# A change to a kernel

A Trainium2 kernel in raw Bass. Each change is traced through the code before it is run; then its result is given, and at the end why.

## The inputs

From the reference program:

~~~python
kernel_name = 'mk_conv_preact_d4_conv_nchw64_r2_c9aec5'
~~~

The reference program's inputs, by name, type and shape:

~~~text
x: float32 [4, 32, 96, 96]
L0_conv_w_qkv: float32 [96, 32]
L0_conv_rel_h: float32 [1, 14, 1, 4]
L0_conv_rel_w: float32 [1, 1, 14, 4]
L1_conv_W_ih: float32 [512, 32]
L1_conv_W_hh: float32 [512, 128]
L1_conv_b_ih: float32 [512]
L1_conv_b_hh: float32 [512]
L1_conv_W_lin: float32 [32, 128]
L1_conv_b_lin: float32 [32]
L2_conv_p_w: float32 [18, 32, 3, 3]
L2_conv_p_b: float32 [18]
L2_conv_m_w: float32 [9, 32, 3, 3]
L2_conv_m_b: float32 [9]
L2_conv_conv_w: float32 [32, 32, 3, 3]
L3_conv_M: float32 [8, 8]
~~~

## The kernel

This version passes the check below. Parts that the changes do not touch are left out, as marked.

~~~python
import itertools
from contextlib import ExitStack
import concourse.bass as bass
from concourse import mybir
F32 = mybir.dt.float32
BF16 = mybir.dt.bfloat16
I32 = mybir.dt.int32
U32 = mybir.dt.uint32
ALU = mybir.AluOpType
ACT = mybir.ActivationFunctionType
AX = mybir.AxisListType
P = 128
B, C, H, W = 4, 32, 96, 96
J = 4
R = H // J
HALO = 3
XR = R + 2 * HALO
GN_EPS = 1e-5
BLOCK = 8
# ... lines 20 to 22 left out
NB = 6
# ... lines 24 to 30 left out
NT = R // BLOCK
NG = 2 * NT
# ... lines 33 to 38 left out
HID = 128
CHUNKS = ((0, 8), (8, 24), (24, 48), (48, 96))
CHUNK = max(b - a for a, b in CHUNKS)
LIN = 8
GATE_OF = (1, 2, 0, 3)
BOTH_GATE_OF = (2, 0, 1, 3)
WARM = 4
HIST = 16
NTAP = 9
PADW = W + 2
NOFF = 2 * NTAP
NOUT = NOFF + NTAP
# ... lines 51 to 57 stand in the diff
CHUNK_OF = [(p, sum(rows[:m]), rows[m]) for p, rows in enumerate(OFFSET_ROWS) for m in range(len(rows))]
CHUNKS_UPTO = [sum(len(rows) for rows in OFFSET_ROWS[:p]) for p in range(B + 1)]
UNITS = R * NCOL
UNIT_AT = [(n, u) for n, (_, _, rows) in enumerate(CHUNK_OF) for u in range(rows * NCOL)]
GUNITS = NCOL
NGRP = UNITS // GUNITS
GN = GUNITS * BLK
ADDS = 2
NADD = NGRP // ADDS
# ... lines 67 to 75 stand in the diff
FIRST = 4
HALVES = ((0, FIRST), (FIRST, NPAIR))
USES = ((("q", 0), ("o", 0), ("o", 1)), (("k", 0), ("k", 1)), (("v", 0), ("v", 1)), (("v", 2),))
def use_at(G, b, s):
    if s >= len(USES[b]):
        return None
    kind, i = USES[b][s]
    of = {"q": G + 2, "k": G + 2, "v": G + 1, "o": G - 1}[kind]
    return (kind, of, i) if 0 <= of < NG else None
# ... lines 85 to 102 left out
MISC = misc_order()
NM = len(MISC)
MISC_NUMBER = {use: n for n, use in enumerate(MISC)}
def prep_points(p):
    return TABLE_POINTS + 2 * len(OFFSET_ROWS[p])
def due_parts():
    stages = [(6 + 3 * NU + W + prep_points(0), 0)]
    for p in range(1, B):
        stages += [(6 + 3 * NU, ATTENDED[p]), (W, STEPPED[p]), (prep_points(p), PREPARED[p])]
    stages += [(NT + 1, SHARED[0]), (NT + 1, SHARED[1]), (REST[0], SHARED[1] + REST[0]), (NT + 1, SHARED[2]),
               (REST[1] - FLUSH, B * UNITS), (FLUSH, B * UNITS)]
# ... lines 114 to 118 left out
def first_point(due, units):
    return next(i for i, n in enumerate(due) if n >= PARTS * units)
def convolution_points(due):
    convolve_at, add_at = [], []
    for k in range(B * NGRP):
# ... lines 124 to 131 left out
TABLE_POINTS = 4
# ... lines 133 to 136 left out
SHARED = (213, 216, 230)
REST = (10, 58 + FLUSH)
DUE = due_parts()
CONVOLVE_AT, ADD_AT = convolution_points(DUE)
def network(nc, x_in, l0, l1, l2, l3, out):
    w_q, w_k, w_v, rel, head_mask, head_rows, ones_rows = l0
# ... lines 143 to 149 stand in the diff
    ctx = ExitStack()
    with ctx:
        def sb(name, shape, dt=F32, where=ctx):
            return where.enter_context(nc.sbuf_tensor(name, shape, dt))
        def sem(name):
            return ctx.enter_context(nc.semaphore(name))
        x = sb("x", [P, B, XR, W])
# ... lines 157 to 181 left out
        conv_stats = sb("conv_stats", [P, B, 6 * NADD])
        index = sb("index", [P, SLOTS2, CH, NTAP], I32)
        weight = sb("weight", [P, SLOTS2, CH, NTAP, 4])
# ... lines 185 to 201 left out
            kst = sb("kst", [P, KR, 2, NB, KEYS], BF16, where=a0)
# ... lines 203 to 209 left out
        with ExitStack() as a1:
            xs = sb("xs", [P, J, W, R], BF16, where=a1)
            xn = sb("xn", [P, CHUNK, R], where=a1)
            part = sb("part", [P, 3, CHUNK, R], BF16, where=a1)
            sig = sb("sig", [HID, 3, W], where=a1)
            gc = sb("gc", [HID, 2, W], where=a1)
            prod = sb("prod", [HID, 2, W], where=a1)
            tcell = sb("tcell", [HID, W], where=a1)
            hist = sb("hist", [HID, HIST, W], where=a1)
            ones = sb("ones", [96, 2 * W], BF16, where=a1)
# ... lines 220 to 227 stand in the diff
            raw = sb("raw", [P, CH, BLK], where=a2)
            pos = sb("pos", [P, CH, NOFF], where=a2)
            posi = sb("posi", [P, CH, NOFF], I32, where=a2)
            flo = sb("flo", [P, CH, NOFF], where=a2)
            gt = sb("gt", [P, CH, NOFF], where=a2)
            frac = sb("frac", [P, CH, NOFF], where=a2)
            rest = sb("rest", [P, CH, NOFF], where=a2)
            mask = sb("mask", [P, CH, NTAP], where=a2)
            mx0 = sb("mx0", [P, CH, NTAP], where=a2)
            mx1 = sb("mx1", [P, CH, NTAP], where=a2)
# ... lines 238 to 256 left out
        lin_ps = [bank[5 if p == 0 else 7][:, 0:LIN * R] for p in range(B)]
        turn_ps = bank[1:5]
# ... lines 259 to 261 left out
        x_loaded = [[sem(f"x_loaded{p}{i}") for i in range(3)] for p in range(B)]
# ... lines 263 to 282 left out
        ones_in = sem("ones_in")
# ... lines 284 to 331 left out
        hid_done = sem("hid_done")
        lin_done = sem("lin_done")
        lin_added = sem("lin_added")
        halo_in = sem("halo_in")
        base_in = sem("base_in")
        taps_in = sem("taps_in")
# ... lines 338 to 345 stand in the diff
        raw_done = sem("raw_done")
        mask_done = sem("mask_done")
        chain = sem("chain")
        index_ready = sem("index_ready")
        gathered = [sem(f"gathered{i}") for i in range(RING)]
# ... lines 351 to 363 left out
        MATH = 21
# ... lines 365 to 367 left out
        def wait(eng, s, value):
            if value > 0:
                eng.wait_ge(s, value)
        def windows_of(strip_rows):
            (part, parts), (row, rows), (col, _) = strip_rows.ap
            return bass.AP(strip_rows.tensor, strip_rows.offset, [[part, parts], [BLOCK * col, NB], [row, rows], [col, WIN]])
        def image(p):
            return x[:, p, HALO:HALO + R, :]
        block = ctx.enter_context(nc.Block())
        @block.sync
        def _(sp):
            def load_x(p):
                for i in range(3):
                    rows = slice((0, 11, 19)[i], (11, 19, XR)[i])
                    sp.dma_start(x[:, p, rows, :], x_in[p, :, rows, :]).then_inc(x_loaded[p][i], 16)
            def store_k(p, G, i):
                GG = NG * p + G
                sp.wait_ge(*((k_cast, 2 * GG + i + 1) if i < 2 else (k_split, GG + 1)))
                terms = K_TERMS[i]
                sp.dma_start(k_parts[G % 2, :, terms, :],
                             kp[:, i].rearrange("p b n -> p (b n)").unsqueeze(1).to_broadcast(
                                 [P, terms.stop - terms.start, NB * KEYS])).then_inc(parts_stored[G % 2], 16)
            def store_q(p, G):
                sp.wait_ge(q_split, NG * p + G + 1)
                for terms in K_TERMS:
                    sp.dma_start(q_parts[G % 2, :, terms, :],
                                 qp[:, 0:terms.stop - terms.start].rearrange("p i b s q -> p i (b s q)")).then_inc(parts_stored[G % 2], 16)
            def stacks_free(p, G):
                for j in range(KR):
                    wait(sp, stacked[j], 32 * (NG * p + G - 1))
            def load_stack(p, U):
                G, j = U // J, U % J
                sp.wait_ge(parts_stored[G % 2], 16 * STORES * (NG // 2 * p + G // 2 + 1))
                wait(sp, st_done, NB * (NU * p + U - KR + 1))
                for stack, parts in ((kst[0:ROWS, j].rearrange("p a k n -> p a (k n)"), k_parts),
                                     (qst[0:ROWS, j].rearrange("p a k s q -> p a (k s q)"), q_parts)):
                    sp.dma_start(stack, parts[G % 2, C * j:C * (j + 1)].rearrange("(g r) t n -> (r t) g n", r=2 * D)).then_inc(
                        stacked[j], 16)
            def place_maxima(p, U):
                sp.wait_ge(m_split, 2 * (NU * p + U + 1))
                for i in range(2):
# ... lines 409 to 414 stand in the diff
                    for i in range(3):
                        store_k(p, G, i)
                    store_q(p, G)
                    if G == 0:
                        for U in range(KR):
                            load_stack(p, U)
# ... lines 421 to 436 left out
            def sequence_parts(p):
                sp.wait_ge(x_added, 2 * NG * (p + 1))
                for dst, src in ((whh[:, :], w_hh), (wlin[:, :], w_lin)):
                    sp.dma_start(dst, src).then_inc(steps_in, 16)
                for k, (first, last) in enumerate(CHUNKS):
                    n = len(CHUNKS) * p + k
                    sp.wait_ge(part_ready, n + 1)
                    sp.dma_start(x_parts[:, :, first:last, :], part[:, :, 0:last - first, :]).then_inc(parts_out, 16)
                    sp.wait_ge(parts_out, 16 * (n + 1))
                    for row, piece in enumerate((0, 1, 2, 0)):
                        sp.dma_start(xs[C * row:C * (row + 1), :, first:last, :].rearrange("c j t f -> c j (t f)"),
                                     x_parts[:, piece, first:last, :].rearrange("(j c) t f -> c j (t f)", j=J)).then_inc(xs_in[k], 16)
# ... lines 449 to 463 stand in the diff
                    sp.dma_start(out[p, :, BS * r:BS * (r + 1), :], image(p)[:, BS * r:BS * (r + 1), :]).then_inc(out_stored, 16)
            load_x(0)
            for dst, src in ((wih, w_ih), (bias_a[0:96], b_ih), (bias_b[0:96], b_hh), (ml, m_left), (mr, m_right), (same, same_block)):
                sp.dma_start(dst, src).then_inc(temps_in, 16)
            for dst, src in ((hrows[:, :, :, :, :].rearrange("p b k s c -> p (b k s c)"), head_rows),
                             (blin[:, :], b_lin), (wout[:, :, :].rearrange("p t o -> p (t o)"), out_w), (obias[:, :], out_bias)):
                sp.dma_start(dst, src).then_inc(later_in, 16)
            sp.wait_ge(quart_in, 16)
            sp.wait_ge(consts_in, 16 * 6)
            for p in range(1, B):
                load_x(p)
            for p in range(B):
# ... lines 476 to 478 left out
            for p in range(B):
                store_rows(p)
            sp.wait_ge(out_stored, 16 * NT * B)
        @block.gpsimd
        def _(pool):
            n = 0
            def then(ins):
                nonlocal n
                ins.then_inc(pool_step, 1)
                n += 1
                pool.wait_ge(pool_step, n)
# ... lines 490 to 492 left out
            then(pool.tensor_copy(wb[:, :], wih))
            then(pool.tensor_tensor(wih, wih, wb[:, :], ALU.subtract))
            then(pool.tensor_copy(wa[0:96, :], wb[0:96, :]))
            then(pool.tensor_copy(wb[:, :], wih))
            then(pool.tensor_copy(wa[96:128, :], wb[96:128, :]))
            then(pool.tensor_tensor(wih, wih, wb[:, :], ALU.subtract))
            then(pool.tensor_copy(wb[0:32, :], wih[0:32, :]))
            then(pool.memset(wb[96:128, :], 0.0))
            then(pool.tensor_tensor(bias_a[0:96], bias_a[0:96], bias_b[0:96], ALU.add))
            then(pool.tensor_copy(bw[0:96, :], bias_a[0:96]))
            then(pool.tensor_tensor(bias_a[0:96], bias_a[0:96], bw[0:96, :], ALU.subtract))
            then(pool.tensor_copy(bw[32:64, :], bias_a[32:64]))
            then(pool.tensor_copy(bw[64:96, :], bias_a[64:96]))
            then(pool.tensor_tensor(bias_a[64:96], bias_a[64:96], bw[64:96, :], ALU.subtract))
            then(pool.tensor_copy(bw[64:96, :], bias_a[64:96]))
            then(pool.tensor_tensor(kron[:, :], ml, mr, ALU.mult))
            then(pool.tensor_tensor(kron[:, :], kron[:, :], same, ALU.mult))
            pool.sem_inc(weights_ready, 1)
            for p in range(B):
                pool.wait_ge(tab_stored, 16 * len(TSTORES) * (p + 1))
                for u in range(UNITS):
# ... lines 514 to 517 left out
                    wait(pool, reduced, uu - RING + 1)
                    pool.sem_inc(pool_passed, 1)
                    for n in range(NTAP):
                        at = index[:, chunk % SLOTS2, i, n:n + 1].bitcast(U32)
                        pool.indirect_dma_start(
                            out=got[:, uu % RING, n, :], out_offset=None, in_=tables[p],
                            in_offset=bass.IndirectOffsetOnAxis(ap=at, axis=0)).then_inc(gathered[uu % RING], 16)
        @block.scalar
        def _(act):
# ... lines 527 to 539 left out
            def attention(p):
                def windows(G):
# ... lines 542 to 546 left out
                    act.activation(xwin[:, :, :].rearrange("p b (i j) -> p b i j", j=WIN), windows_of(strip[:, G % 2]),
                                   ACT.Copy).then_inc(win_ready, 1)
                def read_q(G):
                    GG = NG * p + G
                    act.wait_ge(misc_done, NM * p + MISC_NUMBER["q", G, 0] + 1)
                    wait(act, q_split, GG)
                    for slot in range(2):
                        act.activation(q32[:, :, slot, :].rearrange("p k (i j) -> p k i j", j=BLOCK),
                                       misc_ps[:, 0:NB * QS].rearrange("p (i k j) -> p k i j", k=NB, j=BLOCK),
                                       ACT.Copy, scale=hmask[:, slot:slot + 1]).then_inc(q32_ready, 1)
                def cast_q(G, i):
                    GG = NG * p + G
                    if i == 0:
                        wait(act, parts_stored[(GG - 1) % 2], 16 * STORES * ((GG - 1) // 2 + 1))
# ... lines 561 to 563 left out
                    act.activation(qp[:, i], q32[:, :, :, :], ACT.Copy).then_inc(q_cast, 1)
                def cast_k(G, i):
                    GG = NG * p + G
                    if i == 0:
                        wait(act, parts_stored[(GG - 1) % 2], 16 * STORES * ((GG - 1) // 2 + 1))
# ... lines 569 to 571 left out
                    act.activation(kp[:, i], k32[:, :, :], ACT.Copy).then_inc(k_cast, 1)
                def read_v(G, i):
# ... lines 574 to 576 left out
                    act.activation(v[:, G % 2, 4 * i:4 * i + 4, :, :, 0:D].rearrange("p t b h d -> p t (b h) d"),
                                   misc_ps[0:HKEYS, :].rearrange("p (t m d) -> p t m d", t=4, d=D), ACT.Copy).then_inc(v_ready, 1)
                def read_o(G, i):
                    GG = NG * p + G
                    act.wait_ge(misc_done, NM * p + MISC_NUMBER["o", G, i] + 1)
                    wait(act, x_added, 2 * (GG - 1) + i + 1)
                    rows = last_ps[i] if G == NG - 1 else misc_ps
                    act.activation(sums_in[:, i].rearrange("p k n -> p (k n)"), rows[:, 0:NB * QS], ACT.Copy).then_inc(sums_in_done, 1)
                def exps(U, blk):
                    n = NB * (NU * p + U) + blk
                    act.wait_ge(st_done, n + 1)
                    wait(act, pv_done, n - PSLOTS + 1)
# ... lines 589 to 593 left out
                act.activation(v[:, :, :, :, :, D:D + 1].rearrange("p l t b h d -> p (l t b h) d"),
                               ident[0:HKEYS, 0:1].unsqueeze(1).to_broadcast([HKEYS, 2 * NB * 2 * J * HEADS, 1]), ACT.Copy,
# ... lines 596 to 634 left out
            def lstm(p):
                def cast_part(k, i):
# ... lines 637 to 642 left out
                    act.activation(part[:, i, 0:T], xn[:, 0:T], ACT.Copy).then_inc(part_cast, 1)
# ... lines 644 to 669 left out
                    act.wait_ge(cell_done, tt + 1)
                    act.activation(tcell[:, :], gc[:, 1, :], ACT.Tanh).then_inc(tanh_done, 1)
                    for k, at in ((2, 2), (3, 10)):
                        if t in (at, at + 2):
                            cast_part(k, (t - at) // 2)
            def prepare(p):
# ... lines 676 to 690 stand in the diff
                    for half in range(2):
                        act.wait_ge(off_done, 2 * n + half + 1)
                        act.activation(ot[:, cols * half:cols * (half + 1)], off_ps[half][:, 0:cols], ACT.Identity,
                                       bias=obias[:, 0:1]).then_inc(off_out, 1)
                def masks(n):
                    N = CHUNK_OF[n][2] * NCOL
                    act.wait_ge(raw_done, n + 1)
                    wait(act, chain, MATH * n)
                    act.activation(mask[:, 0:N, :], raw[:, 0:N, NOFF:NOUT], ACT.Sigmoid).then_inc(mask_done, 1)
# ... lines 700 to 714 stand in the diff
                def normed(r):
                    n = NT * p + r
                    wait(act, row_turned, n - 1)
                    rows = x[:, p, HALO + BS * r:HALO + BS * (r + 1), :].rearrange("p h (c w) -> p c h w", w=PAIR)
                    act.activation(xr[:, r % 2].rearrange("p c (h w) -> p c h w", w=PAIR), rows, ACT.Identity,
                                   bias=shift[:, p % 2, 3:4], scale=rstd[:, p % 2, 3:4]).then_inc(row_normed, 1)
                def evacuate(r):
                    n = NT * p + r
                    act.wait_ge(row_turned, n + 1)
                    wait(act, row_multiplied, n - 1)
                    for i, (a, b) in enumerate(HALVES):
                        act.activation(xt[:, r % 2, a:b, :], t_ps[i][:, 0:P * (b - a)].rearrange("p (c n) -> p c n", n=P),
                                       ACT.Copy).then_inc(turned_out, 1)
                normalise()
                act.wait_ge(tab_stored, 16 * len(TSTORES) * B)
# ... lines 730 to 733 left out
            for p in range(B):
# ... lines 735 to 737 left out
            for p in range(B):
                transform(p)
        @block.vector
        def _(dve):
# ... lines 742 to 746 left out
            def combine(p, kind, records):
# ... lines 748 to 751 left out
                of = conv_stats[:, p, 0:6 * records] if kind == 3 else stats[:, par, kind, 0:6 * records]
                dve.bn_aggr(mv[:, :], of).then_inc(gn_aggr, 1)
                dve.wait_ge(gn_mean, i + 1)
                dve.tensor_copy(mean[:, par, kind:kind + 1], mean_ps).then_inc(gn_step, 1)
                dve.wait_ge(gn_step, 3 * i + 1)
                dve.tensor_tensor(dev[:, :], mv[:, 0:1], mean[:, par, kind:kind + 1], ALU.subtract).then_inc(gn_step, 1)
                dve.wait_ge(gn_step, 3 * i + 2)
                dve.scalar_tensor_tensor(out=var[:, :], in0=dev[:, :], scalar=dev[:, 0:1], in1=mv[:, 1:2],
                                         op0=ALU.mult, op1=ALU.add).then_inc(gn_dev, 1)
                dve.wait_ge(gn_std, i + 1)
                dve.reciprocal(rstd[:, par, kind:kind + 1], std[:, :]).then_inc(gn_step, 1)
                dve.wait_ge(gn_step, 3 * i + 3)
                dve.scalar_tensor_tensor(out=shift[:, par, kind:kind + 1], in0=mean[:, par, kind:kind + 1], scalar=-1.0,
                                         in1=rstd[:, par, kind:kind + 1], op0=ALU.mult, op1=ALU.mult).then_inc(gn_ready, 1)
                gn_count += 1
                dve.wait_ge(gn_ready, gn_count)
            def record(p, kind, k, pixels):
                nonlocal records_made
                to = conv_stats[:, p, 6 * k:6 * k + 6] if kind == 3 else stats[:, p % 2, kind, 6 * k:6 * k + 6]
                dve.bn_stats(to, pixels).then_inc(stats_done, 1)
                records_made += 1
            def weigh(uu):
                slot, (chunk, at) = uu % RING, UNIT_AT[uu]
                if uu % GUNITS == 0:
                    wait(dve, weighted, 2 * uu)
                    dve.tensor_copy(weight_ps, weight[:, chunk % SLOTS2, at:at + GUNITS].rearrange("p u n k -> p (u n k)")).then_inc(
# ... lines 778 to 783 left out
                dve.tensor_tensor(corners, corners, w[:, :, 0:3].unsqueeze(3).to_broadcast([P, NTAP, 3, C]), ALU.mult).then_inc(weighted, 1)
                wait(dve, reduced, uu)
                dve.tensor_tensor(sum_ps, got[:, slot, :, 3 * C:4 * C], w[:, :, 3:4].to_broadcast([P, NTAP, C]), ALU.mult).then_inc(weighted, 1)
            def add_corners(uu):
                slot = uu % RING
                dve.wait_ge(weighted, 2 * uu + 2)
                dve.tensor_tensor(sum_ps, sum_ps, got[:, slot, :, 2 * C:3 * C], ALU.add).then_inc(corners_added, 1)
                dve.wait_ge(corners_added, 2 * uu + 1)
                dve.tensor_tensor(sum_ps, sum_ps, got[:, slot, :, C:2 * C], ALU.add).then_inc(corners_added, 1)
            def turn(uu):
                k, i = uu // GUNITS, uu % GUNITS
                dve.wait_ge(corners_added, 2 * uu + 2)
                wait(dve, samp_turned, uu)
                dve.tensor_tensor(samp[:, :, :], sum_ps, got[:, uu % RING, :, 0:C], ALU.add).then_inc(reduced, 1)
                dve.wait_ge(reduced, uu + 1)
                if i == 0:
                    wait(dve, convolved, k - 1)
                dve.transpose(turned[:, k % 2, :, BLK * i:BLK * (i + 1)], samp[:, :, :]).then_inc(samp_turned, 1)
            def add_rows(n):
                p, k = n // NADD, n % NADD
                dve.wait_ge(convolved, ADDS * (n + 1))
                rows = image(p)[:, ADDS * k:ADDS * (k + 1), :].rearrange("p h w -> p (h w)")
                dve.tensor_tensor(rows, out_ps[n % 2], rows, ALU.add).then_inc(rows_added, 1)
                dve.wait_ge(rows_added, n + 1)
                record(p, 3, k, rows)
            def point():
                nonlocal point_count, parts_done, adds_done
                i = point_count
                point_count += 1
                while parts_done < DUE[i]:
                    if parts_done % PARTS == 0:
                        weigh(parts_done // PARTS)
                    elif parts_done % PARTS == 1:
                        add_corners(parts_done // PARTS)
                    else:
                        turn(parts_done // PARTS)
                    parts_done += 1
                while adds_done < B * NADD and ADD_AT[adds_done] <= i:
                    add_rows(adds_done)
                    adds_done += 1
            def points(n):
                for i in range(n):
                    point()
            def attention(p):
                def load_strip(G):
# ... lines 829 to 837 left out
                    dve.tensor_scalar(strip[:, G % 2, :, to], x[:, p, BLOCK * t:BLOCK * t + WIN, of], rstd[:, p % 2, 0:1],
                                      shift[:, p % 2, 0:1], ALU.mult, ALU.add).then_inc(strip_ready, 1)
                def read_k(G, i):
                    GG = NG * p + G
                    dve.wait_ge(misc_done, NM * p + MISC_NUMBER["k", G, i] + 1)
                    if i == 0:
                        wait(dve, k_split, GG)
                    half = slice(HKEYS * i, HKEYS * (i + 1))
                    dve.tensor_tensor(k32[:, :, half].rearrange("p b (i j) -> p b i j", j=WIN),
                                      windows_of(misc_ps[:, 0:HWIN * SCOLS].rearrange("p (i j) -> p i j", j=SCOLS)),
                                      relb[:, half].rearrange("p (i j) -> p i j", j=WIN).unsqueeze(1).to_broadcast([P, NB, HWIN, WIN]),
                                      ALU.add).then_inc(k32_ready, 1)
# ... lines 850 to 870 left out
                def split_max(U):
# ... lines 872 to 876 left out
                    dve.tensor_scalar(mparts[:, U % 2, 0, :], src, -1.0, None, ALU.mult).then_inc(m_split, 1)
                    dve.wait_ge(m_split, 2 * UU + 1)
                    dve.scalar_tensor_tensor(out=mparts[:, U % 2, 1, :], in0=src, scalar=-1.0, in1=mparts[:, U % 2, 0, :],
                                             op0=ALU.mult, op1=ALU.subtract).then_inc(m_split, 1)
# ... lines 881 to 888 left out
                def add_attention(G, i):
# ... lines 890 to 893 left out
                    dve.tensor_tensor(sums_in[:, i, 0, :], sums_in[:, i, 0, :], sums_in[:, i, 1, :], ALU.mult).then_inc(quot_done, 1)
                    dve.wait_ge(quot_done, n + 1)
                    top = BLOCK * (G // 2)
                    rows = image(p)[:, top:top + BLOCK, NB * BLOCK * (G % 2):NB * BLOCK * (G % 2 + 1)].rearrange(
                        "p i (t b j) -> p t b i j", b=2, j=BLOCK)[:, :, i]
                    dve.tensor_tensor(rows, sums_in[:, i, 0, :].rearrange("p (t i j) -> p t i j", i=BLOCK, j=BLOCK), rows,
                                      ALU.add).then_inc(x_added, 1)
# ... lines 901 to 907 left out
                wait(dve, tab_stored, 16 * len(TSTORES) * p)
# ... lines 909 to 915 left out
                dve.tensor_scalar(x[0:C, p, 0:HALO, :], x[0:C, p, 0:HALO, :], 0.0, mean[0:C, p % 2, 0:1],
                                  ALU.mult, ALU.add).then_inc(pads_mean, 1)
                dve.tensor_scalar(x[P - C:P, p, HALO + R:XR, :], x[P - C:P, p, HALO + R:XR, :], 0.0, mean[P - C:P, p % 2, 0:1],
                                  ALU.mult, ALU.add).then_inc(pads_mean, 1)
# ... lines 920 to 949 left out
                for U in range(NU):
                    G, b = U // J, U % J
                    for s in range(3):
# ... lines 953 to 975 left out
                        point()
# ... lines 977 to 981 left out
            def lstm(p):
                def columns(k):
# ... lines 984 to 987 left out
                    dve.tensor_scalar(xn[:, 0:last - first], image(p).rearrange("p f t -> p t f")[:, first:last, :],
                                      mean[:, p % 2, 1:2], rstd[:, p % 2, 1:2], ALU.subtract, ALU.mult).then_inc(y_ready, 1)
# ... lines 990 to 997 left out
                def add_linear(g):
                    n = W // LIN * p + g
                    dve.wait_ge(lin_done, n + 1)
                    cols = image(p)[:, :, LIN * g:LIN * (g + 1)]
                    dve.scalar_tensor_tensor(out=cols, in0=lin_ps[p].rearrange("p (t f) -> p f t", f=R), scalar=blin[:, 0:1],
                                             in1=cols, op0=ALU.add, op1=ALU.add).then_inc(lin_added, 1)
# ... lines 1004 to 1017 left out
                for t in range(W):
                    tt = W * p + t
                    if p == 0:
                        dve.wait_ge(f_act, tt + 1)
                        dve.tensor_tensor(prod[:, 1, :], sig[:, 0, :], gc[:, 1, :], ALU.mult).then_inc(prods_done, 1)
                        dve.wait_ge(g_act, tt + 1)
                        dve.wait_ge(i_act, tt + 1)
                        dve.tensor_tensor(prod[:, 0, :], sig[:, 1, :], gc[:, 0, :], ALU.mult).then_inc(prods_done, 1)
                        dve.wait_ge(prods_done, 2 * (tt + 1))
                    else:
                        dve.wait_ge(if_act, tt - W + 1)
                        dve.tensor_tensor(prod[:, :, :].rearrange("p k n -> p (k n)"), sig[:, 0:2].rearrange("p k n -> p (k n)"),
                                          gc[:, :, :].rearrange("p k n -> p (k n)"), ALU.mult).then_inc(prods_done, 1)
                        dve.wait_ge(prods_done, W + tt + 1)
                    dve.tensor_tensor(gc[:, 1, :], prod[:, 0, :], prod[:, 1, :], ALU.add).then_inc(cell_done, 1)
                    dve.wait_ge(o_act, tt + 1)
                    dve.wait_ge(tanh_done, tt + 1)
                    dve.tensor_tensor(hist[:, t % HIST, :], sig[:, 2, :], tcell[:, :], ALU.mult).then_inc(hid_done, 1)
# ... lines 1036 to 1038 left out
                        if t == at:
                            columns(k)
                        if t == at + 2:
                            rest_part(k)
                        if t == at + 4:
                            last_part(k)
# ... lines 1045 to 1059 stand in the diff
                dve.tensor_scalar(x[P - C:P, p, HALO + R:HALO + R + 2, :], x[P - C:P, p, HALO + R:HALO + R + 2, :], 0.0,
# ... lines 1061 to 1076 stand in the diff
                assert n < SLOTS2 or parts_done // PARTS >= sum(NCOL * rows for _, _, rows in CHUNK_OF[:n - SLOTS2 + 1])
                def then(ins):
                    nonlocal k
                    ins.then_inc(chain, 1)
                    k += 1
                    dve.wait_ge(chain, k)
                rows, cols = flo[:, 0:N, 0:NTAP], flo[:, 0:N, NTAP:NOFF]
                part_of = gt[:, 0:N, 0:NTAP]
                flat = gt[:, 0:N, NTAP:NOFF]
                dve.wait_ge(off_out, 2 * n + 2)
                if first == 0:
                    dve.wait_ge(base_in, 16 * (p + 1))
                wait(dve, mask_done, n)
                dve.transpose(raw[:, 0:N, :].rearrange("p u o -> p (u o)"), ot[:, 0:N * BLK]).then_inc(raw_done, 1)
                dve.wait_ge(raw_done, n + 1)
                then(dve.tensor_tensor(pos[:, 0:N, :], raw[:, 0:N, 0:NOFF], base[:, first:first + N], ALU.add))
                then(dve.tensor_scalar(pos[:, 0:N, :], pos[:, 0:N, :], 0.0, float(PADW - 1), ALU.max, ALU.min))
                then(dve.tensor_copy(posi[:, 0:N, :], pos[:, 0:N, :]))
                then(dve.tensor_copy(flo[:, 0:N, :], posi[:, 0:N, :]))
                then(dve.tensor_tensor(gt[:, 0:N, :], flo[:, 0:N, :], pos[:, 0:N, :], ALU.is_gt))
                then(dve.tensor_tensor(flo[:, 0:N, :], flo[:, 0:N, :], gt[:, 0:N, :], ALU.subtract))
                then(dve.tensor_tensor(frac[:, 0:N, :], pos[:, 0:N, :], flo[:, 0:N, :], ALU.subtract))
                then(dve.tensor_scalar(rest[:, 0:N, :], frac[:, 0:N, :], -1.0, 1.0, ALU.mult, ALU.add))
# ... lines 1100 to 1108 stand in the diff
                then(dve.tensor_tensor(mx1[:, 0:N, :], mask[:, 0:N, :], frac[:, 0:N, 0:NTAP], ALU.mult))
                for q, (mxq, fy) in enumerate(((mx0, rest), (mx0, frac), (mx1, rest), (mx1, frac))):
                    dve.tensor_tensor(weight[:, n % SLOTS2, 0:N, :, q], mxq[:, 0:N, :], fy[:, 0:N, NTAP:NOFF], ALU.mult).then_inc(chain, 1)
                    k += 1
                dve.wait_ge(index_ready, n + 1)
                dve.sem_inc(chain, (n + 1) * MATH - k)
                dve.wait_ge(chain, (n + 1) * MATH)
            def transform(p):
                def add(r):
                    n = NT * p + r
                    dve.wait_ge(row_multiplied, n + 1)
                    for i, (a, b) in enumerate(HALVES):
                        rows = image(p)[:, BS * r:BS * (r + 1), PAIR * a:PAIR * b].rearrange("p h (c w) -> p c h w", w=PAIR)
                        dve.wait_ge(row_normed, n + 1)
                        dve.tensor_tensor(rows, o_ps[i][:, 0:P * (b - a)].rearrange("p (c h w) -> p c h w", h=BS, w=PAIR), rows,
                                          ALU.add).then_inc(row_added, 1)
                combine(p, 3, NADD)
                for r in range(NT):
                    add(r)
                    if p < B - 1:
                        point()
                if p < B - 1:
                    point()
            for p in range(B):
# ... lines 1133 to 1137 left out
            points(REST[0])
            transform(2)
            points(REST[1])
            transform(3)
        @block.tensor
        def _(pe):
# ... lines 1144 to 1154 left out
            def convolve(k):
                n = k // ADDS
                pe.wait_ge(samp_turned, GUNITS * (k + 1))
                if k % ADDS == 0:
                    wait(pe, rows_added, n)
# ... lines 1160 to 1163 left out
            def point():
                nonlocal point_count, groups_done
                i = point_count
                point_count += 1
                while groups_done < B * NGRP and CONVOLVE_AT[groups_done] <= i:
                    convolve(groups_done)
                    groups_done += 1
            def points(n):
                for i in range(n):
                    point()
            def attention(p):
                def misc_free(n):
                    if n == 0:
                        wait(pe, sums_in_done, 2 * NG * p)
                        return
                    kind, of, i = MISC[n - 1]
                    if kind == "k":
                        pe.wait_ge(k32_ready, 2 * (NG * p + of) + i + 1)
                    if kind == "q":
                        pe.wait_ge(q32_ready, 2 * (NG * p + of) + 2)
                    if kind == "v":
                        pe.wait_ge(v_ready, 3 * (NG * p + of) + i + 1)
                    if kind == "o":
                        pe.wait_ge(sums_in_done, 2 * (NG * p + of) + i + 1)
                    if kind == "max":
                        pe.wait_ge(m_split, 2 * (NU * p + of) + 2)
                def out_rows(to, i, columns):
                    N = BLOCK * NB * BLOCK // 2
                    for k in range(2):
                        for slot in range(2):
                            for j in columns:
                                mm = pe.matmul(to[C * j:C * (j + 1), N * k:N * (k + 1)], hrows[:, i, k, slot, :],
# ... lines 1196 to 1224 left out
                def fill(U, j):
# ... lines 1226 to 1229 left out
                    wait(pe, s_read, f - 1)
# ... lines 1231 to 1236 left out
                def turned_scores(U, blk):
# ... lines 1238 to 1241 left out
                    wait(pe, exp_done, n - SLOTS[p] + 1)
# ... lines 1243 to 1249 left out
                def sums(U, s):
# ... lines 1251 to 1253 left out
                    if s == 0:
                        pe.wait_ge(v_ready, 3 * (NG * p + G) + 3)
                        wait(pe, pv_read, UU)
# ... lines 1257 to 1322 left out
            def lstm(p):
                def both_inputs(first):
                    for k, (begin, _) in enumerate(CHUNKS):
                        if first == begin:
                            pe.wait_ge(xs_in[k], 64 * (p + 1))
                    wait(pe, o_act, W * p + first)
                    xin = xs[:, :, first:first + 2, :].rearrange("p j t f -> p t j f")
                    for n, g in enumerate(BOTH_GATE_OF):
# ... lines 1331 to 1336 left out
                def both_recurrence(t):
                    pe.wait_ge(hid_done, W * p + t)
                    h = W * (t % 2)
                    for n, g in enumerate(BOTH_GATE_OF):
# ... lines 1341 to 1344 left out
                def inputs(first, last, gates):
                    for k, (begin, _) in enumerate(CHUNKS):
# ... lines 1347 to 1377 left out
                def linear(g):
                    wait(pe, lin_added, W // LIN * p + g)
                    at = LIN * g % HIST
                    for j in range(J):
                        mm = pe.matmul(lin_ps[p][C * j:C * (j + 1), :], wlin[:, :], hist[:, at:at + LIN, R * j:R * (j + 1)], start=True, stop=True)
# ... lines 1383 to 1394 left out
                for t in range(W):
# ... lines 1396 to 1407 left out
                        linear(t // LIN - 1)
                    elif p == 0 and t < W - 1:
                        keep_warm()
                    point()
                pe.wait_ge(hid_done, W * (p + 1))
# ... lines 1413 to 1422 stand in the diff
                            mm = pe.transpose(dst[:, s], near[:, r, s:s + PADW], ident[:, :])
                    mm.then_inc(tab_turned, 1)
                def offsets(n):
# ... lines 1426 to 1431 stand in the diff
                            top = first + rows // 2 * half + tap // 3
                            mm = pe.matmul(off_ps[half][:, 0:rows // 2 * W], cw[:, tap, :],
                                           near[:, top:top + rows // 2, tap % 3:tap % 3 + W], start=(tap == 0), stop=(tap == NTAP - 1))
# ... lines 1435 to 1449 stand in the diff
                    pe.wait_ge(row_normed, n + 1)
                    wait(pe, turned_out, 2 * n)
                    for c in range(NPAIR):
                        i = c // FIRST
                        mm = pe.transpose(t_ps[i][:, P * (c - FIRST * i):P * (c - FIRST * i + 1)], xr[:, r % 2, c, :], ident[:, :])
                    mm.then_inc(row_turned, 1)
                def multiply(r):
                    n = NT * p + r
                    pe.wait_ge(turned_out, 2 * n + 2)
                    wait(pe, row_added, 2 * n)
# ... lines 1460 to 1465 left out
                turn(0)
                for r in range(NT):
                    if r + 1 < NT:
                        turn(r + 1)
                    multiply(r)
                    if p < B - 1:
                        point()
                if p < B - 1:
                    point()
            pe.wait_ge(quart_in, 16)
            pe.wait_ge(pv_zero, 1)
            for p in range(B):
# ... lines 1478 to 1482 left out
            points(REST[0])
            transform(2)
            points(REST[1])
            transform(3)
def kernel(**inputs):
# ... lines 1488 to 1493 left out
    def put(name, array):
        array = np.ascontiguousarray(array)
        arrays[name] = array
        return nc.dram_tensor(name, array.shape, mybir.dt.from_np(array.dtype), kind="ExternalInput").ap()
# ... lines 1498 to 1516 left out
    ones_rows = nc.dram_tensor("ones_rows", [2, KR * 2 * NB * KEYS], BF16, kind="ExternalInput").ap()
# ... lines 1518 to 1521 left out
    def bias_rows(b):
        rows = np.zeros((96, 4 * HID), np.float32)
        rows[0] = rows[32] = rows[64] = b
        return rows
# ... lines 1526 to 1528 left out
    conv_w = np.zeros((C, NTAP, BLK), np.float32)
    conv_w[:, :, 0:NOUT] = np.concatenate([a["L2_conv_p_w"], a["L2_conv_m_w"]]).transpose(1, 2, 3, 0).reshape(C, NTAP, NOUT)
# ... lines 1531 to 1533 left out
    base = np.zeros((P, R, NCOL, 2, NTAP), np.float32)
    base[:, :, :, 0, :] = 1 + (R * (p // BLK))[:, None, None, None] + np.arange(R)[:, None, None] + (tap // 3 - 1)
    base[:, :, :, 1, :] = 1 + (p % BLK)[:, None, None, None] + BLK * np.arange(NCOL)[:, None] + (tap % 3 - 1)
    out_w = a["L2_conv_conv_w"].transpose(1, 2, 3, 0).reshape(C, NTAP, C)
    l2 = [put("conv_w", diagonal(conv_w)), put("out_bias", bias.reshape(P, 1)), put("pix_base", base.reshape(P, -1)),
# ... lines 1539 to 1551 left out
~~~

## The check

Each version is built for the chip and then run in the instruction-level simulator with its race detector on. The run must end, and the outputs must be finite and agree with the reference within bounds. A version can fail by a data race, a semaphore race, a deadlock, NaN or inf, wrong values, a read of memory that it has not written, or a refusal by the build. The simulator fills memory that was never written with NaN and refuses most reads of bytes that still belong to an earlier tile.

## Change 1, to the kernel above

~~~diff
--- before.py
+++ after.py
@@ -51,7 +51,8 @@
 BLK = 32
 NCOL = W // BLK
 TROWS = R + 2
-TABLE = TROWS * PADW * J
+NROWS = TROWS + 1
+TABLE = PADW * J * NROWS
 MROWS = 8
 CH = MROWS * NCOL
 OFFSET_ROWS = ((4, 8, 8, 4), (8, 8, 8), (8, 8, 8), (8, 8, 8))
@@ -67,9 +68,10 @@
 SLOTS2 = 4
 RING = 6
 TURNS = [(r, r + 1) for r in range(1, R + 2, 2)] + [(0,)]
-HIGH_ORDER = [i + 1 - 2 * (i % 2) for i in range(len(TURNS) - 2)] + [len(TURNS) - 2]
-HIGH_AT = {i: n + 1 for n, i in enumerate(HIGH_ORDER)}
-TSTORES = ((1, 4, 2, 2), (4, 9, 4, 6), (9, 17, 8, 10), (17, 24, 12, 12), (24, 26, 13, 13), (0, 1, 14, 13))
+NEAR_ROWS = ((0, 9), (9, 17), (17, NROWS))
+NEAR_FOR = [next(n + 1 for n, (_, b) in enumerate(NEAR_ROWS) if max(rows) < b) for rows in TURNS]
+EARLY = 4
+TSTORES = ((1, 9, 4), (9, 17, 8), (17, 25, 12), (25, 27, 13), (0, 1, 14))
 BS = 8
 PAIR = 2 * BS
 NPAIR = W // PAIR
@@ -143,7 +145,7 @@
     w_ih, w_hh, b_ih, b_hh, w_lin, b_lin = l1
     conv_w, out_bias, pix_base, out_w, identity, quarter = l2
     m_left, m_right, same_block = l3
-    tables = [nc.dram_tensor(f"sample_table{p}", [TABLE, 4 * C], F32, kind="Internal").ap() for p in range(B)]
+    tables = [nc.dram_tensor(f"sample_table{p}", [TABLE, 2 * C], F32, kind="Internal").ap() for p in range(B)]
     k_parts = nc.dram_tensor("k_parts", [2, P, NTERM, NB * KEYS], BF16, kind="Internal").ap()
     q_parts = nc.dram_tensor("q_parts", [2, P, NTERM, NB * 2 * QS], BF16, kind="Internal").ap()
     x_parts = nc.dram_tensor("x_parts", [P, 3, W, R], BF16, kind="Internal").ap()
@@ -220,8 +222,8 @@
             whh = sb("whh", [HID, 4 * HID], where=a1)
             wlin = sb("wlin", [HID, C], where=a1)
         with ExitStack() as a2:
-            near = sb("near", [P, TROWS + 1, PADW + 1], where=a2)
-            tab = sb("tab", [PADW, TROWS, J, 4 * C], where=a2)
+            near = sb("near", [P, NROWS, PADW + 1], where=a2)
+            tab = sb("tab", [PADW, J, NROWS, 2 * C], where=a2)
             base = sb("base", [P, UNITS, NOFF], where=a2)
             cw = sb("cw", [P, NTAP, J * BLK], where=a2)
             ot = sb("ot", [P, CH * BLK], where=a2)
@@ -338,8 +340,7 @@
         near_pads = sem("near_pads")
         near_ready = sem("near_ready")
         tab_turned = sem("tab_turned")
-        tab_low = sem("tab_low")
-        tab_high = sem("tab_high")
+        tab_copied = sem("tab_copied")
         tab_stored = sem("tab_stored")
         off_done = sem("off_done")
         off_out = sem("off_out")
@@ -409,6 +410,7 @@
                     sp.dma_start(qst[ROWS + i:ROWS + i + 1, U % KR], mparts[0:2 * NB, U % 2, i, :]).then_inc(m_placed[U % KR], 16)
             def attention(p):
                 wait(sp, tab_stored, 16 * len(TSTORES) * p)
+                wait(sp, chain, MATH * CHUNKS_UPTO[p])
                 sp.dma_start(kst[ROWS:ROWS + 2].rearrange("p l a k n -> p (l a k n)"), ones_rows).then_inc(ones_in, 16)
                 for G in range(2):
                     stacks_free(p, G)
@@ -449,15 +451,15 @@
             def prepare(p):
                 sp.wait_ge(lin_added, W // LIN * (p + 1))
                 wait(sp, tab_stored, 16 * len(TSTORES) * p)
-                sp.dma_start(base[:, :, :].rearrange("p u n -> p (u n)"), pix_base).then_inc(base_in, 16)
-                sp.dma_start(cw[:, :, :].rearrange("p t o -> p (t o)"), conv_w).then_inc(taps_in, 16)
                 sp.dma_start(x[C:P, p, HALO - 1, :], x[0:P - C, p, HALO + R - 1, :]).then_inc(halo_in, 16)
                 sp.dma_start(x[0:P - C, p, HALO + R, :], x[C:P, p, HALO, :]).then_inc(halo_in, 16)
-                rows_of = tables[p].rearrange("(s r j) k -> s r (j k)", s=PADW, j=J)
-                for a, b, low, high in TSTORES:
-                    sp.wait_ge(tab_low, len(TURNS) * p + low)
-                    sp.wait_ge(tab_high, (len(TURNS) - 1) * p + high)
-                    sp.dma_start(rows_of[:, a:b, :], tab[:, a:b].rearrange("s r j k -> s r (j k)")).then_inc(tab_stored, 16)
+                sp.dma_start(cw[:, :, :].rearrange("p t o -> p (t o)"), conv_w).then_inc(taps_in, 16)
+                sp.dma_start(base[:, :, :].rearrange("p u n -> p (u n)"), pix_base).then_inc(base_in, 16)
+                rows_of = tables[p].rearrange("(s j r) k -> s j r k", s=PADW, j=J)
+                for a, b, copies in TSTORES:
+                    sp.wait_ge(tab_copied, len(TURNS) * p + copies)
+                    sp.dma_start(rows_of[:, :, a:b, :].rearrange("s j r k -> s j (r k)"),
+                                 tab[:, :, a:b, :].rearrange("s j r k -> s j (r k)")).then_inc(tab_stored, 16)
             def store_rows(p):
                 for r in range(NT):
                     sp.wait_ge(row_added, 2 * (NT * p + r + 1))
@@ -676,15 +678,12 @@
                 def near_rows(a, b):
                     act.activation(near[:, a:b, 1:1 + W], x[:, p, HALO - 1 + a:HALO - 1 + b, :], ACT.Identity,
                                    bias=shift[:, p % 2, 2:3], scale=rstd[:, p % 2, 2:3]).then_inc(near_ready, 1)
-                def low(i):
-                    rows = [r for r in TURNS[i] if r < TROWS]
-                    if i % 2 == 0 or i not in HIGH_AT:
-                        act.wait_ge(tab_turned, len(TURNS) * p + i + 1)
-                    else:
-                        act.wait_ge(tab_high, (len(TURNS) - 1) * p + HIGH_AT[i])
-                    act.activation(tab[:, rows[0]:rows[-1] + 1, :, 0:2 * C],
+                def copy_rows(i):
+                    rows = TURNS[i]
+                    act.wait_ge(tab_turned, len(TURNS) * p + i + 1)
+                    act.activation(tab[:, :, rows[0]:rows[-1] + 1, :].rearrange("p j r k -> p r j k"),
                                    turn_ps[i % 4][0:PADW, 0:2 * P * len(rows)].rearrange("p (r j k) -> p r j k", j=J, k=2 * C),
-                                   ACT.Copy).then_inc(tab_low, 1)
+                                   ACT.Copy).then_inc(tab_copied, 1)
                 def offsets(n):
                     wait(act, raw_done, n)
                     cols = CHUNK_OF[n][2] * NCOL * BLK // 2
@@ -700,15 +699,17 @@
                 normalise()
                 act.wait_ge(near_pads, 4 * (p + 1))
                 wait(act, tab_stored, 16 * len(TSTORES) * p)
-                for a in range(1, R, 8):
-                    near_rows(a, a + 8)
-                for i in range(len(TURNS)):
-                    if i == 4:
-                        act.wait_ge(halo_in, 32 * (p + 1))
-                        near_rows(R + 1, R + 3)
-                        near_rows(0, 1)
-                    low(i)
-                for n in range(CHUNKS_UPTO[p], CHUNKS_UPTO[p + 1]):
+                act.wait_ge(halo_in, 32 * (p + 1))
+                for a, b in NEAR_ROWS:
+                    near_rows(a, b)
+                for i in range(EARLY):
+                    copy_rows(i)
+                offsets(CHUNKS_UPTO[p])
+                for i in range(EARLY, len(TURNS)):
+                    if i == 9:
+                        masks(CHUNKS_UPTO[p])
+                    copy_rows(i)
+                for n in range(CHUNKS_UPTO[p] + 1, CHUNKS_UPTO[p + 1]):
                     offsets(n)
                     masks(n)
             def transform(p):
@@ -1045,15 +1046,6 @@
                     point()
                 add_linear(W // LIN - 1)
             def prepare(p):
-                def high(i):
-                    rows = [r for r in TURNS[i] if r >= 1]
-                    if i % 2 == 0:
-                        dve.wait_ge(tab_low, len(TURNS) * p + i + 1)
-                    else:
-                        dve.wait_ge(tab_turned, len(TURNS) * p + i + 1)
-                    dve.tensor_copy(tab[:, rows[0] - 1:rows[-1], :, 2 * C:4 * C],
-                                    turn_ps[i % 4][0:PADW, 0:2 * P * len(rows)].rearrange("p (r j k) -> p r j k", j=J, k=2 * C)).then_inc(
-                                        tab_high, 1)
                 combine(p, 2, 6)
                 dve.tensor_scalar(x[0:C, p, HALO - 1, :], x[0:C, p, HALO - 1, :], 0.0, mean[0:C, p % 2, 2:3],
                                   ALU.mult, ALU.add).then_inc(near_pads, 1)
@@ -1061,16 +1053,13 @@
                                   mean[P - C:P, p % 2, 2:3], ALU.mult, ALU.add).then_inc(near_pads, 1)
                 dve.memset(near[:, :, 0:1], 0.0).then_inc(near_pads, 1)
                 dve.memset(near[:, :, 1 + W:PADW + 1], 0.0).then_inc(near_pads, 1)
-                wait(dve, tab_stored, 16 * len(TSTORES) * p)
-                for n, i in enumerate(HIGH_ORDER):
-                    high(i)
-                    if n % 4 == 3:
-                        point()
                 point()
                 for n in range(CHUNKS_UPTO[p], CHUNKS_UPTO[p + 1]):
                     point()
                     pixel_math(n)
                     point()
+                    if n == CHUNKS_UPTO[p]:
+                        points(TABLE_POINTS - 1)
             def pixel_math(n):
                 p, first, N = CHUNK_OF[n][0], NCOL * CHUNK_OF[n][1], NCOL * CHUNK_OF[n][2]
                 k = n * MATH
@@ -1100,9 +1089,8 @@
                 then(dve.tensor_scalar(part_of, rows, float(R), None, ALU.is_ge))
                 for j in range(2, J):
                     then(dve.scalar_tensor_tensor(out=part_of, in0=rows, scalar=float(R * j), in1=part_of, op0=ALU.is_ge, op1=ALU.add))
-                then(dve.scalar_tensor_tensor(out=flat, in0=cols, scalar=float(TROWS), in1=rows, op0=ALU.mult, op1=ALU.add))
-                then(dve.tensor_scalar(flat, flat, float(J), None, ALU.mult))
-                dve.scalar_tensor_tensor(out=index[:, n % SLOTS2, 0:N], in0=part_of, scalar=float(1 - R * J), in1=flat,
+                then(dve.scalar_tensor_tensor(out=flat, in0=cols, scalar=float(NROWS * J), in1=rows, op0=ALU.mult, op1=ALU.add))
+                dve.scalar_tensor_tensor(out=index[:, n % SLOTS2, 0:N], in0=part_of, scalar=float(NROWS - R), in1=flat,
                                          op0=ALU.mult, op1=ALU.add).then_inc(index_ready, 1)
                 dve.wait_ge(mask_done, n + 1)
                 then(dve.tensor_tensor(mx0[:, 0:N, :], mask[:, 0:N, :], rest[:, 0:N, 0:NTAP], ALU.mult))
@@ -1413,10 +1401,9 @@
                 linear(W // LIN - 1)
             def prepare(p):
                 def turn(i):
-                    pe.wait_ge(near_ready, 5 * p + min(i // 4 + 1, 3) if i < 12 else 5 * p + i - 8)
+                    pe.wait_ge(near_ready, len(NEAR_ROWS) * p + NEAR_FOR[i])
                     if i >= 4:
-                        pe.wait_ge(tab_low, len(TURNS) * p + i - 3)
-                        pe.wait_ge(tab_high, (len(TURNS) - 1) * p + HIGH_AT[i - 4])
+                        pe.wait_ge(tab_copied, len(TURNS) * p + i - 3)
                     for n, r in enumerate(TURNS[i]):
                         dst = turn_ps[i % 4][0:PADW, 2 * P * n:2 * P * (n + 1)].rearrange("p (j s c) -> p s j c", j=J, c=C)
                         for s in range(2):
@@ -1426,6 +1413,7 @@
                     _, first, rows = CHUNK_OF[n]
                     if first == 0:
                         pe.wait_ge(taps_in, 16 * (p + 1))
+                        pe.wait_ge(near_ready, len(NEAR_ROWS) * p + (1 if rows + 2 <= NEAR_ROWS[0][1] else 2))
                     for half in range(2):
                         wait(pe, off_out, 2 * (n - 1) + half + 1)
                         for tap in range(NTAP):
@@ -1435,15 +1423,18 @@
                         mm.then_inc(off_done, 1)
                         point()
                 combine()
-                for i in range(len(TURNS)):
+                for i in range(EARLY):
+                    turn(i)
+                point()
+                offsets(CHUNKS_UPTO[p])
+                for i in range(EARLY, len(TURNS)):
                     turn(i)
                     if i % 4 == 3:
                         point()
                 point()
-                for n in range(CHUNKS_UPTO[p], CHUNKS_UPTO[p + 1]):
+                for n in range(CHUNKS_UPTO[p] + 1, CHUNKS_UPTO[p + 1]):
                     offsets(n)
-                pe.wait_ge(tab_low, len(TURNS) * (p + 1))
-                pe.wait_ge(tab_high, (len(TURNS) - 1) * (p + 1))
+                pe.wait_ge(tab_copied, len(TURNS) * (p + 1))
             def transform(p):
                 def turn(r):
                     n = NT * p + r
~~~

### Trace

1. The hunks in order.
- Constants: `NROWS` = 27, `TABLE` = 98·4·27 rows. `HIGH_ORDER` goes; `NEAR_ROWS`, `NEAR_FOR`, `EARLY` and a five-entry `TSTORES` arrive.
- `tables[p]` halves its row to 2C.
- `near` keeps its size; `tab` becomes [98, 4, 27, 64].
- `tab_low`/`tab_high` become `tab_copied`.
- SP attention gains a `chain` wait.
- SP prepare reorders its loads and stores with the new layout.
- ACT: `copy_rows` replaces `low`; the first chunk's `offsets`/`masks` move among the copies.
- DVE: `high` is removed and the points are moved.
- Index arithmetic changes and drops one `then`.
- PE: waits change, and the first chunk's `offsets` moves between turns 3 and 4.

2. Table addressing. R = 24, TROWS = 26, PADW = 98. The row number is s·108 + j·27 + r. The new code computes `flat` = cols·108 + rows, then adds part·(27−24). With row = 24j + r this is cols·108 + 27j + r, which matches. Clamped rows reach 97: j = 3, r = 25. A 4C gather starting there takes rows 25 and 26, the last of its j block. At cols = 97 the index is 97·108+81+25 = 10582, and one row on is 10583 of 10584. The result is in bounds, and exact in fp32.

3. Is the order of the gathered 4C elements preserved? The old entry was low = near row r at columns s, s+1, and high = row r+1. Now k holds (s, c) for one row, and the next table row holds r+1. The order is identical, so the weights keep their meaning.

4. Does the gather accept a 2C-wide source and a 4C-wide destination? `out=got[:, uu % RING, n, :]` is 128 elements, as `got[..., 3 * C:4 * C]` shows, and `in_=tables[p]` is rows of 64. If the index scales by the source row and the length follows the destination, the two adjacent rows arrive. The Trainium skill does not say how the builder treats the mismatch; this stays a residual risk of refusal.

5. Coverage. TURNS is 13 pairs (1,2)…(25,26) plus (0,), 14 in all. `copy_rows(0)` writes rows 1–2 from 512 fp32, one bank; `copy_rows(12)` rows 25–26; `copy_rows(13)` row 0 from 256 columns. Stores: (1,9) needs turns 0–3, count 4; (9,17) 8; (17,25) 12; (25,27) 13; (0,1) 14. All 27 rows are written before they are stored, and Pool waits 16·5·(p+1) on `tab_stored`.

6. `near`. Blocks (0,9), (9,17), (17,27) read x rows 2 to 28 of 30, the same span as before, after `halo_in` 32(p+1) and `near_pads` 4(p+1). NEAR_FOR is 1 for turns 0–3, 2 for 4–7, 3 for 8–12, and 1 for row 0. Columns 0 and 97–98 come from the memsets, and the transposes read columns 0–98. Early offsets: image 0 has 4 rows, reads near rows 0–5, and waits for 1. Later images read rows 0–9 and wait for 2. No unwritten byte is read.

7. PSUM. Turn i waits `tab_copied` ≥ 14p + i − 3 before reusing bank i%4, so ACT has left it. Could `off_ps`, whose definition is left out, share banks 1–4? In the old PE order, `offsets` followed turn 13 with no wait on the last four copies, which cover all four banks. The passing version would have collided there, so the banks are apart. The last `add_linear` precedes DVE `combine`, hence `near_ready`, hence the early offsets; `lin_ps` is finished.

8. `chain` count. The chained operations number 8 + 3 + 1 + 2 + 4 = 18, where there were 19. MATH stays 21, but `dve.sem_inc(chain, (n + 1) * MATH - k)` now adds 3 rather than 2, and the next wait demands the full total. Consumers wait on multiples of 21, reachable only with every increment in. `flat` is followed by its wait before `index` reads it.

9. Memory moved by the smaller `tab`. `near` takes 10692 bytes and `tab` 27648, so `base` now starts at 38368 within the region instead of 63968. In a1: xs 18432, xn to 23040, part to 29952, sig, gc, prod, tcell to 33024, hist to 39168, ones to 39552, whh to 41600, wlin to 41728. So `base` newly covers the tail of hist, ones, whh and wlin. Its DMA follows `sp.wait_ge(lin_added, W // LIN * (p + 1))`, which the last linear matmul feeds; TensorE matmuls complete in program order, so earlier readers of whh and ones are done. Closed.

10. Against a0, the SP write of `kst` now also waits `MATH * CHUNKS_UPTO[p]`. That total implies `mask_done`, `off_out` and `off_done`, so ACT and PE have left raw, ot, cw and near too. ACT's write of ones into `v` in attention has its preceding waits left out; nothing printed shows it running ahead of DVE.

11. Points. DVE: 1 + 2·len + 3. PE: 1 after turn 3, 2 per chunk, turns 7 and 11, then one more: 4 + 2·len. Both match `prep_points`.

12. Can the reordered points deadlock? DVE does p1, p2, `pixel_math(n0)`, then p3 to p6. PE does turns 0–3, p1, half 0, p2, half 1, p3, turns 4–7, p4, turns 8–11, p5. `pixel_math` needs both halves; PE has only p1 and p2 before half 1, and DVE has issued those. It also needs `mask_done`, from `masks` at i == 9, after copies 4–8, hence PE turn 8, after PE p3 and p4. If a `convolve` at PE p3 or p4 needed a `samp_turned` made at DVE p3 or later, the engines would wait in a ring. CONVOLVE_AT is set in lines left out, as are PREPARED and STEPPED. For image 0 nothing is due. For p ≥ 1 the lag decides; FLUSH at the tail hints that the convolution trails its units, but does not prove by how much.

13. The reverse direction: DVE p1 and p2 may wait on `convolved` for groups issued at earlier PE points, and PE reaches p1 and p2 without needing `pixel_math`. The build assertion in `pixel_math` now runs three points earlier for the first chunk of each image. For n = 4 it needs 12 units of image 0, which an attention and an LSTM stage of points should already have covered, though the amounts are not printed.

14. ACT's order: `offsets(n0)` follows copies 0–3, which need only turns 0–3, and waits `off_done` 2n+1 and 2n+2. SP's wait on count 4 is then met. ACT's early `halo_in` needs only the SP halo DMAs, issued before any store wait. No ring appears here.

15. Weighing. Layout, indices, store counts and overlaps all close. Two risks rest on unseen facts: the gather's width mismatch, and the ring of step 12. The riskiest new access is the gather of two adjacent 2C rows, closed for bounds by `NROWS = TROWS + 1`. The forecast is a pass, with deadlock as the chief alternative.

Verdict before the run: it passes the check (chance of passing: 70 in 100).

### Result

The version passed the check. It also gave the right result on a Trainium2 chip.

## Why change 1 passed

A near version failed with a data race:

~~~text
RaceCondition: Single-core race (core 0)
WRITE(kst) without proper synchronization with prior op READ(cw) which is PE instruction #3560, but this WRITE is only synchronized with PE instructions through #3550. The current op is SDMA packets on HWDGE queue of SP (qSPDynamicHW) engines 0,1 (#186 on engine 0).
Prior Instruction I-31554 :  PE Matmult wait:S[off_out]>=2 out=[dt.float32@bank7_set:[[512, 128], [1, 384]]] in=[dt.float32@near_set+792:[[2673, 128], [99, 4], [1, 96]], dt.float32@cw_set:[[1152, 128], [1, 128]]] start_tensor_calc=True stop_tensor_calc=False tile_size=(128, 128) tile_position=(0, 0) 
[cut]
~~~

From that version to this one:

~~~diff
--- before.py
+++ after.py
@@ -411,4 +411,5 @@
             def attention(p):
                 wait(sp, tab_stored, 16 * len(TSTORES) * p)
+                wait(sp, chain, MATH * CHUNKS_UPTO[p])
                 sp.dma_start(kst[ROWS:ROWS + 2].rearrange("p l a k n -> p (l a k n)"), ones_rows).then_inc(ones_in, 16)
                 for G in range(2):
~~~

It could most easily have broken where image 1's attention reuses the SBUF under image 0's tap weights. Halving the last dim of `tab` (26·4·128 fp32 = 53248 bytes, now 4·27·64 = 27648) starts `cw` at 43552 within the region instead of 69152. The near version's message shows that `cw` there shares bytes with `kst`, whose exact place is not printed.

`wait(sp, tab_stored, ...)` covers only the table path; it says nothing about later `offsets`. The added `wait(sp, chain, MATH * CHUNKS_UPTO[p])` does: 84 for image 1, reachable only after `pixel_math` of all four chunks. Each chunk waits `off_out` 2n+2, which follows ACT's `off_done` waits, which follow the matmuls reading `cw`.

The near version lacks exactly this line. Its message names WRITE(kst) by SP against READ(cw) by PE. Wait 2 on `off_out`, 384 columns and `near` offset 792 (row 8 of 99) fit chunk 1, half 1, tap 0 of image 0; the write is likely the `ones_rows` DMA of image 1.

The rule comes from the code's semaphores and the message. Before the change, the larger `tab` likely kept `cw` clear of `kst`.

The trace in hindsight. Step 10 decided it: it derives `off_done` from the `chain` total and names `cw` as left by PE, which is the near version's pair. The weighing, though, ranks the gather as the riskiest access and passes over this one.

The numbers recount: 10582 of 10584 rows, 14 copies, 18 chained operations with 3 added, 4 + 2·len points on both engines, `wlin` ending at 41728.

Steps 4, 12 and 13 rested on builder behaviour or left-out schedules, and step 7 on an inference about `off_ps`. The pass settles that the build takes the 2C table with a 4C destination, that the assertion holds and that no ring forms in this run. The message puts one half of `off_ps` in bank 7. Step 10's doubt about `v` rested on left-out lines; no race was reported.

To carry over. When a buffer in a reused SBUF region shrinks, recompute the offsets of those allocated after it. For each later-phase DMA that may now cover them, check that its wait includes their last reader, not only the reader of the buffer that shrank.
